# A change to a kernel

A Trainium2 kernel in raw Bass. Each change is traced through the code before it is run; then its result is given, and at the end why.

## The inputs

From the reference program:

~~~python
kernel_name = 'mk_flamingo_gated_d2_seqx_r4_6a0ac6'
~~~

The reference program's inputs, by name, type and shape:

~~~text
x: float32 [8, 512, 256]
ctx_1024: float32 [8, 512, 256]
mask_Bx1xS2_if1: int32 [8, 1, 512]
g_xattn: float32 [2]
g_ffn: float32 [2]
L0_xattn_wq: float32 [256, 256]
L0_xattn_bq: float32 [256]
L0_xattn_wk: float32 [256, 256]
L0_xattn_bk: float32 [256]
L0_xattn_wv: float32 [256, 256]
L0_xattn_bv: float32 [256]
L0_xattn_wo: float32 [256, 256]
L0_xattn_bo: float32 [256]
L0_ffn_wg: float32 [256, 8]
L0_ffn_fc1_w: float32 [8, 1024, 256]
L0_ffn_fc1_b: float32 [8, 1024]
L0_ffn_fc2_w: float32 [8, 1024, 256]
L0_ffn_fc2_b: float32 [8, 256]
L0_ffn_ln_gamma: float32 [256]
L0_ffn_ln_beta: float32 [256]
L1_xattn_q_map: float32 [256, 256]
L1_xattn_k_map: float32 [256, 256]
L1_xattn_v_map: float32 [256, 256]
L1_xattn_output_map: float32 [256, 256]
L1_ffn_weight: float32 [256, 256]
L1_ffn_bias: float32 [256]
~~~

## The kernel

This version passes the check below. Parts that the changes do not touch are left out, as marked.

~~~python
from contextlib import ExitStack
import concourse.bass as bass
from concourse import mybir
F32 = mybir.dt.float32
FP8 = mybir.dt.float8e4
BF16 = mybir.dt.bfloat16
F32R = mybir.dt.float32r
I32 = mybir.dt.int32
ACT = mybir.ActivationFunctionType
ALU = mybir.AluOpType
AX = mybir.AxisListType
ds = bass.ds
P = 128
B, SEQ, D = 8, 512, 256
TPB = SEQ // P
NT = B * TPB
N = B * SEQ
KD = D // P
# ... lines 19 to 27 left out
TILES = CHUNK // P
# ... lines 29 to 31 left out
HALF = P // 2
# ... lines 33 to 73 left out
def build(nc, a, out, stop=99):
    ctx = ExitStack()
    with ctx:
        S = Shared()
        S.nc, S.a, S.out, S.w = nc, a, out, {}
        S.sem = lambda name: ctx.enter_context(nc.semaphore(name))
        S.stage_sems, S.sems_ctx = [], ExitStack()
# ... lines 81 to 85 left out
        S.X = sb("X", [P, NT, D])
        S.BIG = sb("BIG", [P, NT, D])
        S.ident = sb("ident", [P, P])
        S.identb = sb("identb", [P, P], BF16)
        S.onesb = sb("onesb", [P, P], BF16)
        S.triu = sb("triu", [P, P], BF16)
        S.rank8 = sb("rank8", [P, E])
        S.half = sb("half", [P, TPB])
        S.tg = sb("tg", [P, 4])
        S.w0 = sb("w0", [P, 4, KD, D])
# ... lines 96 to 104 left out
        S.b1T = sb("b1T", [P, E * KF])
        S.idx = sb("idx", [P, 2, NT])
        S.gate = sb("gate", [P, 2, NT])
        S.logit = sb("logit", [P, NT, E])
        S.slot_get = sb("slot_get", [P, SLOTS], I32)
        S.slot_put = sb("slot_put", [P, SLOTS], I32)
        S.amax = sb("amax", [P, B - 1 + TPB])
        S.wscale, S.wrscale = sb("wscale", [P, 1]), sb("wrscale", [P, 1])
        S.wquant = sb("wquant", [P, KD, D], BF16)
        S.qs = [dram(f"qs{l}", (H, 2, DH, N)) for l in range(2)]
        S.ks = [dram(f"ks{l}", (H, 2, DH, N)) for l in range(2)]
        S.key_centre = [dram(f"key_centre{l}", (8, N)) for l in range(2)]
        S.query_centre = dram("query_centre", (8, SEQ))
        S.outs = [dram(f"outs{l}", (B * G, HG, 32, SEQ)) for l in range(2)]
        S.normed = dram("normed", (N, D))
        S.ytok = dram("ytok", (E * CAP + 2 * N, D))
# ... lines 121 to 138 left out
    S.stage_sems = []
def centre_rows(S):
    rows = S.BIG[0:B, 6 * TPB:8 * TPB, :].bitcast(F32R).rearrange("b (n t) d -> b n (t d)", n=4)
    return rows[:, 0:2, :], rows[:, 2, :], rows[:, 3, :]
def mask_buffer(S, b):
    first = 5 * TPB + (b % 2) * KD
    return S.BIG[:, first:first + KD, :].bitcast(I32).rearrange("p t d -> p (t d)")
def load_mask(S, e, b):
    e.dma_start(mask_buffer(S, b), S.a["mask_Bx1xS2_if1"][b, :, :].broadcast_to([P, SEQ])).then_inc(S.ld_m[b % 2], 16)
def context_buffer(S, b):
    return S.BIG[:, (b % 2) * TPB:(b % 2 + 1) * TPB, :]
def load_context(S, e, b, count):
    e.dma_start(context_buffer(S, b), S.a["ctx_1024"][ds(b, 1), :, :].rearrange("o (t p) c -> p (o t) c", p=P)).then_inc(count, 16)
def load_tokens(S, e, b0, b1, count):
    e.dma_start(S.X[:, b0 * TPB:b1 * TPB, :], S.a["x"][b0:b1, :, :].rearrange("b (t p) c -> p (b t) c", p=P)).then_inc(count, 16)
class Norm:
    def __init__(self, S, sb, sem, n="", sets=2):
        self.S, self.sets = S, sets
# ... lines 157 to 171 left out
    def power(self, e, b, j):
        if past((b + 1) * TPB):
            e.wait_ge(self.agg, (b + 1) * TPB)
        e.tensor_scalar(self.var[j][:, :], self.mv[j][:, :, 1], 1e-5, None, ALU.add).then_inc(self.vard, 1)
# ... lines 176 to 196 left out
    def activate(self, e, b, src, dst, on_gpsimd=True):
# ... lines 198 to 200 left out
        for t in range(TPB):
            e.activation(dst[:, t, :], src[:, t, :], ACT.Identity, bias=self.shift[j][:, t:t + 1],
                         scale=self.rstd[j][:, t:t + 1]).then_inc(self.normed, 1)
# ... lines 204 to 219 left out
        self.S, self.l, self.ctx = S, l, ExitStack()
# ... lines 221 to 254 left out
def max_products(e, banks, q, k, i):
    t, p = i // 2, i % 2
    for hh in range(2):
        at = slice(HALF * hh, HALF * (hh + 1))
        mm = e.matmul(banks[hh], q[at, p, t * P:(t + 1) * P], k[at, p, :], start=True, stop=True)
    return mm
def take_maxima(e, nmax, pair, i):
    t, p = i // 2, i % 2
    return e.tensor_reduce(nmax[:, :].rearrange("p (x y t) -> p x y t", x=2, y=2)[:, :, p, t], pair[:, :, :],
                           AX.X, ALU.max, negate=True)
def take_maxima_apart(e, nmax, banks, i):
    t, p = i // 2, i % 2
    for hh in range(2):
        last = e.tensor_reduce(nmax[:, :].rearrange("p (x y t) -> p x y t", x=2, y=2)[:, hh, p, t:t + 1], banks[hh],
                               AX.X, ALU.max, negate=True)
# ... lines 270 to 306 left out
def load_group(S, l, e, n, q, k, count, which):
    b, g = n // G, n % G
    at = slice(b * SEQ, (b + 1) * SEQ)
    lo, hi = CENTRE
    moves = [(k[lo:hi, :, :], S.key_centre[l][:, at].rearrange("s (o t) -> s o t", o=1).broadcast_to([hi - lo, 2, SEQ])),
             (q[lo:hi, :, :], S.query_centre[:, :].rearrange("s (o t) -> s o t", o=1).broadcast_to([hi - lo, 2, SEQ]))]
    for hh in range(2):
        r, heads = FIRST_ROW[hh], slice(g * HG + hh, (g + 1) * HG, 2)
        moves += [(k[r:r + 2 * DH, :, :], S.ks[l][heads, 0:2, :, at].rearrange("h s d t -> (s d) h t")),
                  (q[r + DH:r + 3 * DH, :, :], S.qs[l][heads, 0:2, :, at].rearrange("h s d t -> (s d) h t")),
                  (k[r + 2 * DH:r + 3 * DH, :, :], S.ks[l][heads, 0, :, at].rearrange("h d t -> d h t")),
                  (q[r:r + DH, :, :], S.qs[l][heads, 0, :, at].rearrange("h d t -> d h t"))]
# ... lines 319 to 329 left out
class Projection:
# ... lines 331 to 334 left out
    def cut_high(self, e, b, evictions):
# ... lines 336 to 338 left out
        e.activation(self.parts[b % self.depth][HI], self.full[:, :, :], ACT.Copy).then_inc(self.high, 1)
# ... lines 340 to 370 left out
def project(S):
    nc, a = S.nc, S.a
    S.values = values = Values(S, 0)
    S.inputs = inputs = Inputs(S, 0)
    ctx, sb, ps, sem = scope(S, "p")
    with ctx:
        cT = [sb(f"cT{p}", [P, KD, SEQ], F32R) for p in ("hi", "lo")]
        hn = S.BIG[:, 2 * TPB:3 * TPB, :]
        hT = [sb(f"hT{p}", [P, KD, SEQ], F32R) for p in ("hi", "lo")]
        mb = S.BIG[:, 4 * TPB:4 * TPB + KD, :].rearrange("p t d -> p (t d)")
# ... lines 381 to 389 left out
        full = S.BIG[:, 3 * TPB:4 * TPB, :].rearrange("p (k t) d -> p k (t d)", k=KD)
# ... lines 391 to 396 left out
        S.ld_c, S.ld_x = [sem(f"first_c{j}") for j in range(2)], [sem(f"ld_x{j}") for j in range(3)]
        S.ld_m, S.ld_small = [sem(f"ld_m{j}") for j in range(2)], sem("ld_small")
# ... lines 399 to 402 left out
        ld, st = sem("ld"), sem("st")
# ... lines 404 to 423 left out
        with nc.Block() as block:
            @block.sync
            def _(e):
# ... lines 427 to 446 left out
                for l, rows in ((0, mparts), (1, both(mzero))):
                    for r in (0, 6):
                        e.dma_start(S.key_centre[l][r:r + 2, :].rearrange("s (b t) -> b s t", b=B), rows.bitcast(F32)).then_inc(st, 16)
                    for r in (2, 4):
                        e.dma_start(S.key_centre[l][r:r + 2, :].rearrange("s (b t) -> b s t", b=B), both(mone).bitcast(F32)).then_inc(st, 16)
                for r, rows in ((0, mone), (2, mzero), (4, mzero), (6, mone)):
                    e.dma_start(S.query_centre[r:r + 2, :], rows[0:2, :].bitcast(F32)).then_inc(st, 16)
                for b in range(B):
                    if b == 2:
                        inputs.wait_first_stored(e)
                        e.wait_ge(st, 16 * 12)
# ... lines 458 to 572 left out
            def _(e):
                load_weight(e, 2, "L0_xattn_wv", ld_raw["v0"])
                load_weight(e, 0, "L0_xattn_wq", ld_raw["q0"])
                def high_weight(n, j):
                    e.wait_ge(tr, n + 1)
                    if j == "v0":
                        e.activation(w[j][HI], columns(pw[j]), ACT.Copy).then_inc(whi, 1)
                    else:
                        e.activation(dims_first(w[j][HI], True), dims_first(columns(pw[j]), False), ACT.Copy,
                                     scale=0.25 if j == "q0" else 1.0).then_inc(whi, 1)
                def high_context(b):
# ... lines 584 to 586 left out
                    e.activation(cT[HI][:, :, :], pC[:, :, :], ACT.Copy).then_inc(high_c, 1)
                def high_tokens(b):
# ... lines 589 to 591 left out
                    e.activation(hT[HI][:, :, :], pH[:, :, :], ACT.Copy).then_inc(high_h, 1)
                def normalise(b):
                    if b:
                        e.wait_ge(turned_h, b)
                    nb.activate(e, b, S.X[:, tiles(b), :], hn)
# ... lines 597 to 608 left out
                e.activation(bq4[:, :], S.w["bq"][:, :], ACT.Copy, scale=0.25).then_inc(one, 1)
                e.wait_ge(one, 1)
                normalise(0)
                for b in range(B):
# ... lines 613 to 617 left out
                    e.activation(values.of(b), by_head(as_tokens(v0_bank(b))), ACT.Copy).then_inc(v_taken, 1)
# ... lines 619 to 625 left out
                e.activation(S.w["wo0"], columns(pw["o0"]), ACT.Copy).then_inc(ev, 1)
                e.activation(S.b1T[:, :], pb, ACT.Copy).then_inc(ev, 1)
# ... lines 628 to 630 left out
            def _(e):
# ... lines 632 to 636 left out
                def stats(b):
# ... lines 638 to 641 left out
                    nb.stats(e, b, b % 2, S.X[:, tiles(b), :])
                def low_queries(b):
                    hi, lo = q0.parts[b % 2]
                    for t in range(KD):
                        e.wait_ge(q0.high, b * KD + t + 1)
                        e.scalar_tensor_tensor(out=lo[:, t, :], in0=q0_bank(b)[:, t, :], scalar=bq4[:, t:t + 1], in1=hi[:, t, :],
                                               op0=ALU.add, op1=ALU.subtract).then_inc(q0.low, 1)
# ... lines 649 to 671 left out
                e.tensor_scalar(mf[:, 0, :], mi, 0.0, -1.0, ALU.not_equal, ALU.add).then_inc(c.up(), 1)
# ... lines 673 to 686 left out
                for b in range(B):
# ... lines 688 to 694 left out
                    for t in range(KD):
                        e.scalar_tensor_tensor(out=k0.full[:, t, :], in0=k0_bank(b)[:, t, :], scalar=S.w["bk"][:, t:t + 1],
                                               in1=mb[:, :], op0=ALU.add, op1=ALU.mult).then_inc(k0.taken, 1)
# ... lines 698 to 717 left out
                e.tensor_tensor(S.w["bo_b"][:, :], S.w["bo_b"][:, :], pv, ALU.add).then_inc(widened, 1)
def out_rows(S, b, g):
    r, kd = (g % 2) * HALF, g // 2
    return S.BIG[r:r + HALF, b * TPB + kd * KD:b * TPB + (kd + 1) * KD, :].rearrange("p t d -> p (t d)")
def attended(S, b, k, t):
    return S.BIG[:, b * TPB + k * KD:b * TPB + (k + 1) * KD, :].rearrange("p t d -> p (t d)")[:, t * P:(t + 1) * P]
# ... lines 724 to 726 left out
class Division:
    ROWS = slice(0, EARLY_BATCHES * H), slice(EARLY_BATCHES * H, B * H)
    def __init__(self, S, l):
        self.S, self.ctx = S, ExitStack()
# ... lines 731 to 735 left out
        self.inverted, self.high, self.low, self.picked, self.spread, self.scaled = (
            S.sem(f"d{l}_{x}") for x in ("inverted", "high", "low", "picked", "spread", "scaled"))
# ... lines 738 to 744 left out
    def cut_high(self, e, part):
        e.wait_ge(self.inverted, part + 1)
        e.activation(self.parts[HI][self.ROWS[part], :], self.rec[self.ROWS[part], :], ACT.Copy).then_inc(self.high, 1)
# ... lines 748 to 754 left out
    def scale(self, e, src, b, k):
        rows = self.S.BIG[:, b * TPB + k * KD:b * TPB + (k + 1) * KD, :].rearrange("p t d -> p (t d)")
        e.wait_ge(self.spread, b * KD + k + 1)
        e.tensor_tensor(rows, rows, src[:, :], ALU.mult).then_inc(self.scaled, 1)
    def spread_rows(self, e, out, b, k):
# ... lines 760 to 764 left out
        rows = self.ROWS[EARLY] if b < EARLY_BATCHES else slice(0, P)
# ... lines 766 to 770 left out
def attention(S, l):
    nc = S.nc
    S.division = division = Division(S, l)
# ... lines 774 to 777 left out
    with ctx:
# ... lines 779 to 815 left out
        with nc.Block() as block:
# ... lines 817 to 851 left out
            def _(e):
# ... lines 853 to 871 left out
                for n in range(NG):
# ... lines 873 to 878 left out
                    if l == 0 and n % G == 1:
                        x = S.X[:, tiles(n // G), :]
                        e.tensor_tensor(x, x, over_tiles(S.w["bo_b"]), ALU.add).then_inc(added, 1)
# ... lines 882 to 885 left out
            def _(e):
# ... lines 887 to 891 left out
                def score_unit(n, i):
# ... lines 893 to 895 left out
                    for hh in range(2):
                        at = slice(HALF * hh, HALF * (hh + 1))
                        mm = e.matmul(score_bank(n * U + i, hh), k[j][at, p, t * P:(t + 1) * P], q[j][at, p, :],
                                      start=True, stop=True)
                    mm.then_inc(scored, 1)
                def values(n, t, half):
# ... lines 902 to 905 left out
                    at = slice(half * D, (half + 1) * D)
                    for h in range(HG):
                        mm = e.matmul(pout[32 * h:32 * h + VW, at], v[:, b * TPB + t, g * HG + h, :], pexp[t][:, h, at],
# ... lines 909 to 943 left out
            def _(e):
                def take_outputs(n):
# ... lines 946 to 948 left out
                    e.activation(osb[n % 2][:, :], pout[:, :], ACT.Copy).then_inc(taken, 1)
# ... lines 950 to 962 left out
            def _(e):
# ... lines 964 to 978 left out
                def quantise_weight():
# ... lines 980 to 997 left out
                    e.tensor_tensor(wa[:, :, :], wv[:, :, :], wm[:, :, :], ALU.add).then_inc(c.up(), 1)
# ... lines 999 to 1011 left out
                for b in range(SCALED_AHEAD):
                    for kd in range(KD):
                        division.scale(e, spread_bank(b, kd), b, kd)
def tiles(b):
    return ds(b * TPB, TPB)
# ... lines 1017 to 1033 left out
def route(S):
    nc, division = S.nc, S.division
    ctx, sb, ps, sem = scope(S, "r")
    with ctx:
# ... lines 1038 to 1041 left out
        pY = [ps(f"pY{j}", [P, TPB, D]) for j in range(2)]
# ... lines 1043 to 1047 left out
        yd, upd, trh, hte, hte_late, ld = (sem(x) for x in ("yd", "upd", "trh", "hte", "hte_late", "ld"))
        LAST_OUTPUT, ON_VECTOR = B - SCALED_AHEAD - 1, B - 2
        def turned(b):
            late = b - LAST_OUTPUT - 2
            return pH if late < 0 else pY[late % 2][:, :, :].rearrange("p t d -> p (t d)").rearrange("p (k q) -> p k q", k=KD)
# ... lines 1053 to 1057 left out
        with nc.Block() as block:
            @block.tensor
            def _(e):
                def spread(b, k):
                    e.wait_ge(division.scaled, b * KD + k)
                    division.spread_rows(e, pD, b, k)
                def output(b):
                    e.wait_ge(division.scaled, (b + 1) * KD)
                    if b >= 2:
                        e.wait_ge(upd, b - 1)
                    output_product(e, S, pY[b % 2], b, S.w["wo0"]).then_inc(yd, 1)
                def turn_normed(b):
# ... lines 1070 to 1075 left out
                    turn(e, S, turned(b), S.BIG[:, tiles(b), :]).then_inc(trh, 1)
                def logits(b):
# ... lines 1078 to 1081 left out
                    apply_weight(e, pL[:, tiles(b), :], hT[b % 2], S.w["wg"]).then_inc(ld, 1)
# ... lines 1083 to 1101 left out
            def _(e):
                def copy(out, src):
                    return e.activation(out, src, ACT.Copy)
                def normalise(b):
                    nb.activate(e, b, S.X[:, tiles(b), :], S.BIG[:, tiles(b), :])
# ... lines 1107 to 1115 left out
            def _(e):
# ... lines 1117 to 1120 left out
                for b in range(B):
                    nb.wait(e, b)
                    e.dma_start(S.normed[b * SEQ:(b + 1) * SEQ, :].rearrange("(t p) d -> p t d", p=P),
                                S.BIG[:, tiles(b), :]).then_inc(kept, 16)
# ... lines 1125 to 1132 left out
            def _(e):
                for i in range(B):
                    x = S.X[:, tiles(i), :]
                    e.wait_ge(yd, i + 1)
                    e.scalar_tensor_tensor(out=x, in0=pY[i % 2][:, :, :], scalar=S.tg[:, 0:1], in1=x,
                                           op0=ALU.mult, op1=ALU.add).then_inc(upd, 1)
                    if i and i + SCALED_AHEAD - 1 < B:
                        division.scale(e, pD, i + SCALED_AHEAD - 1, 1)
# ... lines 1141 to 1149 left out
                    if i + SCALED_AHEAD < B:
                        division.scale(e, pD, i + SCALED_AHEAD, 0)
# ... lines 1152 to 1154 left out
                e.tensor_reduce(lmax[:, :], pL[:, :, :], AX.X, ALU.max).then_inc(greatest, 1)
# ... lines 1156 to 1161 left out
def place(S):
# ... lines 1163 to 1166 left out
    S.fc = fc = ExpertWeights(S)
    S.gathered = [S.sem(f"e_gathered{j}") for j in range(2)]
    with ctx:
        onehot = sb("onehot", [P, 2, NT, E], BF16)
        loc = sb("loc", [P, 2, NT, E])
        sel, keep, at, t2, t3, c0, c1, place_of, key = (sb(x, [P, 2, NT]) for x in (
            "sel", "keep", "at", "t2", "t3", "c0", "c1", "place_of", "key"))
# ... lines 1174 to 1191 left out
        earlier, totals = sb("earlier", [P, NT], BF16), sb("totals", [P, 2 * E], BF16)
        before = sb("before", [P, 2, NT, E], BF16)
# ... lines 1194 to 1199 left out
        first_part = lambda w: (slice(None), w // 2, slice((w % 2) * 4 * P, ((w % 2) * 4 + 4) * P))
        quarter = lambda qq: (qq // 2, slice(qq % 2 * QT, (qq % 2 + 1) * QT))
        with nc.Block() as block:
# ... lines 1203 to 1231 left out
            def _(e):
                e.activation(ex[:, :, :], S.logit[:, :, :], ACT.Exp).then_inc(scalar_done, 1)
                e.wait_ge(ramps, 5)
                e.activation(tile_of[:, :, :], tile_ids[:, :].rearrange("p (t o) -> p t o", o=1).broadcast_to([P, NT, SLOTS]), ACT.Copy
                             ).then_inc(scalar_done, 1)
                for w in ("gamma_b", "beta_b"):
                    e.activation(S.w[w][:, :], S.w[w][:, :], ACT.Copy, scale=S.tg[:, 2:3])
                for w in range(fc.GROUPS):
                    e.wait_ge(fc.trw, w + 1)
                    e.activation(fc.w1T[0][HI][first_part(w)], first_turned[w][:, :, :], ACT.Copy).then_inc(fc.wte, 1)
                e.wait_ge(tabled, KEYED)
                for qq in range(QUARTERS):
# ... lines 1244 to 1246 left out
                    for src, wide, n in ((key, key_wide, SLOTS), (c0, c0_wide, P)):
                        v = src[:, kk, t]
                        e.activation(wide[qq % 2][:, :, :], v.rearrange("p (t o) -> p t o", o=1).broadcast_to(
                            [P, QT, n]), ACT.Copy).then_inc(scalar_done, 1)
                e.wait_ge(fc.ldw2, 16)
                for w in range(fc.GROUPS):
                    e.activation(fc.w2[0][:, 2 * w:2 * w + 2, HI, :], fc.raw[:, 2 * w:2 * w + 2, :], ACT.Copy).then_inc(fc.w2e, 1)
            @block.vector
            def _(e):
# ... lines 1256 to 1267 left out
                e.tensor_reduce(topr[:, 0, :], rank[:, :, :], AX.X, ALU.max).then_inc(c.up(), 1)
# ... lines 1269 to 1272 left out
                e.scalar_tensor_tensor(out=rest[:, :, :], in0=onehot[:, 0, :, :], scalar=-2.0, in1=ex[:, :, :],
                                       op0=ALU.mult, op1=ALU.add).then_inc(c.up(), 1)
                done()
                e.tensor_reduce(top[:, 1, :], rest[:, :, :], AX.X, ALU.max).then_inc(c.up(), 1)
# ... lines 1277 to 1281 left out
                e.tensor_reduce(topr[:, 1, :], rank[:, :, :], AX.X, ALU.max).then_inc(c.up(), 1)
# ... lines 1283 to 1291 left out
                e.tensor_reduce(top[:, 0, :], ex[:, :, :], AX.X, ALU.max).then_inc(c.up(), 1)
# ... lines 1293 to 1297 left out
                e.tensor_tensor(before[0:NT, 1, :, :], before[0:NT, 1, :, :], over_tile(totals[0:NT, 0:E]), ALU.add
                                ).then_inc(prefixed, 1)
                e.tensor_scalar(S.idx[:, :, :], topr[:, :, :], -1.0, float(E), ALU.mult, ALU.add).then_inc(c.up(), 1)
                e.tensor_reduce(lsum[:, :], ex[:, :, :], AX.X, ALU.add).then_inc(c.up(), 1)
# ... lines 1302 to 1304 left out
                e.tensor_reduce(sel[:, :, :], loc[:, :, :, :], AX.X, ALU.add).then_inc(c.up(), 1)
                done()
                e.tensor_scalar(t2[:, :, :], sel[:, :, :], 1.0 / P, -(P + 1) / (2.0 * P), ALU.mult, ALU.add).then_inc(c.up(), 1)
                e.tensor_scalar(at[:, :, :], sel[:, :, :], -1.0, None, ALU.add).then_inc(c.up(), 1)
                e.tensor_scalar(keep[:, :, :], sel[:, :, :], float(CAP + 1), None, ALU.is_lt).then_inc(c.up(), 1)
                done()
                e.tensor_scalar(t3[:, :, :], t2[:, :, :], 1.5 * 2.0 ** 23, None, ALU.add).then_inc(c.up(), 1)
                done()
                e.tensor_scalar(c1[:, :, :], t3[:, :, :], -1.5 * 2.0 ** 23, None, ALU.add).then_inc(c.up(), 1)
                done()
                e.scalar_tensor_tensor(out=place_of[:, :, :], in0=S.idx[:, :, :], scalar=float(CAP // P), in1=c1[:, :, :],
                                       op0=ALU.mult, op1=ALU.add).then_inc(c.up(), 1)
                e.scalar_tensor_tensor(out=c0[:, :, :], in0=c1[:, :, :], scalar=-float(P), in1=at[:, :, :],
                                       op0=ALU.mult, op1=ALU.add).then_inc(c.up(), 1)
                done()
                e.scalar_tensor_tensor(out=key[:, :, :], in0=place_of[:, :, :], scalar=1.0, in1=keep[:, :, :],
                                       op0=ALU.add, op1=ALU.mult).then_inc(tabled, 1)
# ... lines 1322 to 1326 left out
                e.tensor_tensor(gs[:, :], score[:, 0, :], score[:, 1, :], ALU.add).then_inc(c.up(), 1)
# ... lines 1328 to 1359 left out
                e.scalar_tensor_tensor(out=token[:, :], in0=held[:, :], scalar=float(P), in1=pS[:, 1, :],
                                       op0=ALU.mult, op1=ALU.add).then_inc(c.up(), 1)
# ... lines 1362 to 1366 left out
                e.tensor_tensor(lost[:, :], lost[:, :], second[:, :], ALU.add).then_inc(c.up(), 1)
                e.wait_ge(c.sem, c.k - 1)
                e.scalar_tensor_tensor(out=spare[:, :], in0=second[:, :], scalar=-(N - P) / P, in1=spare[:, :],
                                       op0=ALU.mult, op1=ALU.add).then_inc(c.up(), 1)
                e.wait_ge(c.sem, c.k - 1)
                e.scalar_tensor_tensor(out=S.slot_get[:, :], in0=token[:, :], scalar=-float(P), in1=lost[:, :],
                                       op0=ALU.add, op1=ALU.add).then_inc(c.up(), 1)
                e.wait_ge(c.sem, c.k - 1)
                e.scalar_tensor_tensor(out=S.slot_put[:, :], in0=token[:, :], scalar=float(E * CAP - P), in1=spare[:, :],
                                       op0=ALU.add, op1=ALU.add).then_inc(c.up(), 1)
# ... lines 1377 to 1394 left out
    S.sems_ctx = ExitStack()
# ... lines 1396 to 1403 left out
class ExpertWeights:
    GROUPS = 4
    def __init__(self, S):
        self.S, self.ctx = S, ExitStack()
# ... lines 1408 to 1445 left out
    def cut_fc2_low(self, e, n, x, w):
        m, at = n * self.GROUPS + w, slice(2 * w, 2 * w + 2)
        e.wait_ge(self.w2e, 2 * m + 1)
        e.tensor_tensor(self.w2[x][:, at, LO, :], self.raw[:, at, :], self.w2[x][:, at, HI, :], ALU.subtract).then_inc(self.w2e, 1)
    def cut_fc2(self, e, n, x, w):
# ... lines 1451 to 1453 left out
        at = slice(2 * w, 2 * w + 2)
        cut(e, self.w2[x][:, at, HI, :], self.w2[x][:, at, LO, :], self.raw[:, at, :], self.w2e,
# ... lines 1456 to 1463 left out
def experts(S):
    nc, a = S.nc, S.a
    ctx, sb, ps, sem = scope(S, "e")
    with ctx:
# ... lines 1468 to 1475 left out
        pY = [ps(f"pY{t}", [P, 2, D]) for t in range(TILES)]
        ldb = sem("ldb")
        S.first_context = sem("first_context")
# ... lines 1479 to 1482 left out
        S.yst = yst = sem("yst", keep=True)
# ... lines 1484 to 1491 left out
        turn_bank = lambda m, g: turned[:, :, :] if m or not g else pY[g][:, :, :].rearrange("p o d -> p (o d)").rearrange(
            "p (j q) -> p j q", q=P)
        with nc.Block() as block:
# ... lines 1495 to 1509 left out
            def _(e):
# ... lines 1511 to 1536 left out
                def output_tile(s, t):
                    f, x = s % KF, s // KF // NCH % 2
                    token = slice(t * P, (t + 1) * P)
                    e.matmul(pY[t][:, :, :], hid[s % 3][HI][:, token], w2[x][:, f, :, :], start=(f == 0), stop=False)
                    mm = e.matmul(pY[t][:, HI, :], hid[s % 3][LO][:, token], w2[x][:, f, HI, :],
# ... lines 1542 to 1578 left out
            def _(e):
                for s in range(STEPS):
# ... lines 1581 to 1595 left out
                    e.activation(hid[s % 3][HI][:, :], full[s % 2][:, :], ACT.Copy).then_inc(hi, 1)
            @block.vector
            def _(e):
# ... lines 1599 to 1604 left out
                def take_output(m):
                    def first(t):
                        e.wait_ge(down, m * TILES + t + 1)
                        e.tensor_tensor(y[:, t, :], pY[t][:, LO, :], b2[:, :], ALU.add).then_inc(summed, 1)
# ... lines 1609 to 1612 left out
                    for t in range(TILES):
# ... lines 1614 to 1616 left out
                        e.tensor_tensor(y[:, t, :], pY[t][:, HI, :], y[:, t, :], ALU.add).then_inc(ye, 1)
# ... lines 1618 to 1640 left out
            def _(e):
# ... lines 1642 to 1644 left out
                for m in range(CHUNKS):
                    if m < B:
                        x = S.X[:, tiles(m), :]
                        e.tensor_tensor(x, x, over_tiles(S.w["beta_b"]), ALU.add).then_inc(shifted, 1)
# ... lines 1649 to 1659 left out
        last = e.matmul(out[:, t, :], w[:, k, t * P:(t + 1) * P], src[:, k, :], start=(k == 0), stop=(k == KD - 1))
# ... lines 1661 to 1663 left out
        last = project_column(e, out, w, src, t)
    return last
def combine(S):
    nc = S.nc
    S.values = values = Values(S, 1)
    S.inputs = inputs = Inputs(S, 1)
    ctx, sb, ps, sem = scope(S, "c")
    with ctx:
        last = EARLY_GROUPS - 1
# ... lines 1673 to 1694 left out
        with nc.Block() as block:
# ... lines 1696 to 1729 left out
            def _(e):
# ... lines 1731 to 1737 left out
                for b in range(B):
                    x, acc = S.X[:, tiles(b), :], S.BIG[:, tiles(b), :]
                    for kk in range(2):
                        e.wait_ge(got[b % 2][kk], 16 * (b // 2 + 1))
                        for t in range(TPB):
                            e.scalar_tensor_tensor(out=acc[:, t, :], in0=yg[b % 2][:, kk, t, :],
                                                   scalar=S.gate[:, kk, ds(b * TPB + t, 1)], in1=acc[:, t, :],
                                                   op0=ALU.mult, op1=ALU.add).then_inc(added, 1)
# ... lines 1746 to 1753 left out
                    for t in range(TPB):
                        e.scalar_tensor_tensor(out=x[:, t, :], in0=acc[:, t, :], scalar=nb1.rstd[0][:, t:t + 1], in1=x[:, t, :],
                                               op0=ALU.mult, op1=ALU.add).then_inc(upd, 1)
# ... lines 1757 to 1826 left out
            def _(e):
                def take_context(b):
# ... lines 1829 to 1831 left out
                    e.activation(cT[b % 2][:, :, :], pC[:, :, :], ACT.Copy).then_inc(taken_c, 1)
                def take_keys(b):
# ... lines 1834 to 1836 left out
                    e.activation(k1.full[:, :, :], pK[:, :, :], ACT.Copy).then_inc(k1.taken, 1)
                    k1.cut_high(e, b, 1)
                def take_values(b):
                    e.wait_ge(v_done, b + 1)
                    e.activation(values.of(b), by_head(as_tokens(pK)), ACT.Copy).then_inc(v_taken, 1)
                def normalise(b):
# ... lines 1843 to 1845 left out
                    for t in range(TPB):
                        e.activation(hn[:, t, :], S.X[:, b * TPB + t, :], ACT.Identity, bias=shift[b % 2][:, t:t + 1],
                                     scale=nb2.rstd[b % 2][:, t:t + 1]).then_inc(nb2.normed, 1)
                def take_turned(b):
# ... lines 1850 to 1852 left out
                    e.activation(hT[:, :, :], pH[:, :, :], ACT.Copy).then_inc(hte, 1)
                def high_queries(b):
# ... lines 1855 to 1857 left out
                    e.activation(q1[b % 2][HI], pQ[:, :, :], ACT.Copy, scale=0.25).then_inc(q_high, 1)
# ... lines 1859 to 1904 left out
def add_bias(S, e, b):
    x = S.X[:, tiles(b), :]
    return e.tensor_tensor(x, x, over_tiles(S.w["fb_b"]), ALU.add)
def merge(S):
    nc, division = S.nc, S.division
    ctx, sb, ps, sem = scope(S, "m")
    with ctx:
        nb = Norm(S, sb, sem)
        nb.use_shift(sb, sem)
        pY = [ps(f"pY{j}", [P, TPB, D]) for j in range(2)]
        pD = [ps(f"pD{j}", [P, SEQ]) for j in range(KD)]
        pW = ps("pW", [P, KD, D], BF16)
        yd, upd, late, wtr, wte = (sem(x) for x in ("yd", "upd", "late", "wtr", "wte"))
        with nc.Block() as block:
            @block.tensor
            def _(e):
                def spread(b):
                    for k in range(KD):
                        if b > SCALED_AHEAD:
                            e.wait_ge(division.scaled, (b - 1) * KD + k + 1)
                        division.spread_rows(e, pD[k], b, k)
                def output(b):
                    e.wait_ge(division.scaled, (b + 1) * KD)
                    if b >= 2:
                        e.wait_ge(upd, b - 1)
                    output_product(e, S, pY[b % 2], b, S.w["wo1"]).then_inc(yd, 1)
# ... lines 1931 to 1933 left out
                        last = e.transpose(pW[:, k, t * P:(t + 1) * P], S.wquant[:, t, k * P:(k + 1) * P], S.identb[:, :])
                last.then_inc(wtr, 1)
                for b in range(B):
                    if b:
                        output(b)
                    if b + SCALED_AHEAD < B:
                        spread(b + SCALED_AHEAD)
            @block.scalar
            def _(e):
                e.wait_ge(wtr, 1)
                e.activation(quantised_weight(S), pW[:, :, :], ACT.Copy).then_inc(wte, 1)
                e.activation(S.w["fb_b"][:, :], S.w["fb_b"][:, :], ACT.Copy, scale=S.tg[:, 3:4])
                for b in range(B):
                    if b == B - 1:
                        e.wait_ge(late, 2)
                    nb.activate(e, b, S.X[:, tiles(b), :], S.BIG[:, tiles(b), :], b < B - 1)
                    if b == 0:
                        division.cut_high(e, LATE)
            @block.gpsimd
            def _(e):
                for b in range(B - 1):
                    nb.power_and_shift(e, b)
                    if b:
                        nb.wait(e, b - 1)
                        add_bias(S, e, b - 1)
                nb.wait(e, B - 3)
                e.wait_ge(late, 1)
                e.tensor_tensor(nb.rstd[(B - 1) % 2][:, :], nb.var[(B - 1) % 2][:, :], S.half[:, :], ALU.pow).then_inc(nb.powed, 1)
                nb.wait(e, B - 2)
                e.wait_ge(late, 2)
                add_bias(S, e, B - 2)
            @block.vector
            def _(e):
                def scale(b):
                    for k in range(KD):
                        division.scale(e, pD[k], b, k)
                def update(b):
                    x = S.X[:, tiles(b), :]
                    e.wait_ge(yd, b + 1)
                    e.scalar_tensor_tensor(out=x, in0=pY[b % 2][:, :, :], scalar=S.tg[:, 1:2], in1=x, op0=ALU.mult,
                                           op1=ALU.add).then_inc(upd, 1)
                    e.wait_ge(upd, b + 1)
                    if b >= 2:
                        nb.wait(e, b - 2)
                    nb.stats(e, b, b % 2, x)
                def greatest(b):
                    nb.wait(e, b)
                    e.tensor_reduce(S.amax[:, b:b + 1], S.BIG[:, tiles(b), :], AX.XY, ALU.max,
                                    apply_absolute_value=True)
                def last_variance():
                    j = (B - 1) % 2
                    e.wait_ge(nb.agg, B * TPB)
                    e.tensor_scalar(nb.var[j][:, :], nb.mv[j][:, :, 1], 1e-5, None, ALU.add).then_inc(late, 1)
                def last_shift():
                    j = (B - 1) % 2
                    e.wait_ge(nb.powed, B)
                    e.scalar_tensor_tensor(out=nb.shift[j][:, :], in0=nb.mv[j][:, :, 0], scalar=-1.0, in1=nb.rstd[j][:, :],
                                           op0=ALU.mult, op1=ALU.mult).then_inc(late, 1)
                def last_greatest():
                    for t in range(TPB):
                        n = (B - 1) * TPB + t
                        e.wait_ge(nb.normed, n + 1)
                        e.tensor_reduce(S.amax[:, B - 1 + t:B + t], S.BIG[:, n, :], AX.X, ALU.max,
                                        apply_absolute_value=True)
                for b in range(B):
                    update(b)
                    if b == 0:
                        division.invert(e, LATE)
                    if b == 1:
                        division.cut_low(e, LATE)
                    if b + SCALED_AHEAD < B:
                        scale(b + SCALED_AHEAD)
                    if b == B - 1:
                        last_variance()
                    if b:
                        greatest(b - 1)
                    if b == B - 1:
                        last_shift()
                last_greatest()
    S.division.ctx.close()
# ... lines 2014 to 2019 stand in the diff
    with ctx:
        am, scale, rscale, inv1, inv = (sb(x, [P, 1]) for x in ("am", "scale", "rscale", "inv1", "inv"))
        top, kept, rec, factor, ones = sb("top", [1, 1]), sb("kept", [1, 1]), sb("rec", [1, 1]), sb("factor", [1, 1]), sb("ones", [1, P])
        v = [sb(f"v{j}", [P, TPB, D]) for j in range(3)]
        near, halved, half_near = ([sb(f"{x}{j}", [P, TPB, D], FP8) for j in range(3)] for x in ("near", "halved", "half_near"))
        once, twice, minus_twice = (sb(x, [P, P], FP8) for x in ("once", "twice", "minus_twice"))
        vqT = [sb(f"vqT{j}", [P, KD, SEQ], BF16) for j in range(2)]
        o = [sb(f"o{j}", [P, TPB, D]) for j in range(2)]
        wqT = quantised_weight(S)
        pV = [ps(f"pV{j}", [P, KD, SEQ]) for j in range(2)]
        pY = [ps(f"pY{j}", [P, TPB, D]) for j in range(2)]
        pA, pB = pY[0][0:1, 0, 0:P], pY[1][:, 0, 0:1]
        turned, factored, oned = sem("turned"), sem("factored"), sem("oned")
        MOST, FACTOR, SCALE, INVERSE = 1, 5, 6, 9
        scaled, cut_near, cut_half, half_done, signed = (sem(x) for x in ("scaled", "cut_near", "cut_half", "half_done", "signed"))
        trv, vte, yd, fin = (sem(x) for x in ("trv", "vte", "yd", "fin"))
        st = [sem(f"st{j}") for j in range(2)]
        with nc.Block() as block:
# ... lines 2038 to 2048 stand in the diff
                for b in range(BIASED_EARLY, B):
# ... lines 2050 to 2105 stand in the diff
                e.wait_ge(factored, FACTOR)
                e.matmul(pB, ones[:, :], factor[:, :], start=True, stop=True).then_inc(turned, 1)
                e.wait_ge(signed, 3)
                turn_rounded(0)
                e.wait_ge(factored, SCALE)
                output(0)
                turn_rounded(1)
                for b in range(1, B):
                    if b + 1 < B:
                        turn_rounded(b + 1)
                    output(b)
# ... lines 2117 to 2138 stand in the diff
                e.tensor_reduce(top[:, :], pA, AX.X, ALU.max).then_inc(c.up(), 1)
                e.wait_ge(c.sem, c.k)
                e.tensor_scalar(kept[:, :], top[:, :], 1e-12, None, ALU.max).then_inc(c.up(), 1)
                e.wait_ge(c.sem, c.k)
                e.reciprocal(rec[:, :], kept[:, :]).then_inc(c.up(), 1)
                e.wait_ge(c.sem, c.k)
                e.tensor_scalar(factor[:, :], rec[:, :], FP8_MAX, None, ALU.mult).then_inc(c.up(), 1)
                e.wait_ge(turned, 2)
                e.tensor_copy(scale[:, :], pB).then_inc(c.up(), 1)
                e.wait_ge(c.sem, c.k)
                e.reciprocal(rscale[:, :], scale[:, :]).then_inc(c.up(), 1)
                e.wait_ge(c.sem, c.k)
                e.tensor_tensor(inv1[:, :], rscale[:, :], S.wrscale[:, :], ALU.mult).then_inc(c.up(), 1)
                e.wait_ge(c.sem, c.k)
                e.tensor_tensor(inv[:, :], inv1[:, :], S.tg[:, 3:4], ALU.mult).then_inc(c.up(), 1)
                near_part(0)
                half_near_part(0)
                near_part(1)
                half_near_part(1)
                e.wait_ge(factored, INVERSE)
                for b in range(2, B + 2):
                    if b < B:
                        near_part(b)
                        half_near_part(b)
                    if b - 2 >= BIASED_EARLY:
                        e.wait_ge(oned, b - BIASED_EARLY)
                    output(b - 2)
_INS = ['x', 'ctx_1024', 'mask_Bx1xS2_if1', 'g_xattn', 'g_ffn', 'L0_xattn_wq', 'L0_xattn_bq', 'L0_xattn_wk',
        'L0_xattn_bk', 'L0_xattn_wv', 'L0_xattn_bv', 'L0_xattn_wo', 'L0_xattn_bo', 'L0_ffn_wg', 'L0_ffn_fc1_w',
        'L0_ffn_fc1_b', 'L0_ffn_fc2_w', 'L0_ffn_fc2_b', 'L0_ffn_ln_gamma', 'L0_ffn_ln_beta', 'L1_xattn_q_map',
        'L1_xattn_k_map', 'L1_xattn_v_map', 'L1_xattn_output_map', 'L1_ffn_weight', 'L1_ffn_bias']
def kernel(**inputs):
    import numpy as _np
    import concourse.bacc as _bacc
    from concourse import mybir as _mybir
    from concourse.bass_utils import run_bass_kernel_spmd as _run
    nc = _bacc.Bacc("TRN2", target_bir_lowering=False, num_devices=1)
    arrays, args = {}, {}
    for name in _INS:
        v = _np.ascontiguousarray(inputs[name])
        arrays[f"in_{name}"] = v
        args[name] = nc.dram_tensor(f"in_{name}", v.shape, _mybir.dt.from_np(v.dtype), kind="ExternalInput").ap()
    out = nc.dram_tensor("out_x", (B, SEQ, D), _mybir.dt.float32, kind="ExternalOutput").ap()
    build(nc, args, out)
    r = _run(nc, [arrays], core_ids=[0])
    return r.results[0]["out_x"]
~~~

## The check

Each version is built for the chip and then run in the instruction-level simulator with its race detector on. The run must end, and the outputs must be finite and agree with the reference within bounds. A version can fail by a data race, a semaphore race, a deadlock, NaN or inf, wrong values, a read of memory that it has not written, or a refusal by the build. The simulator fills memory that was never written with NaN and refuses most reads of bytes that still belong to an earlier tile.

## Change 1, to the kernel above

~~~diff
--- before.py
+++ after.py
@@ -2014,6 +2014,16 @@
     S.inputs.ctx.close()
     S.values.ctx.close()
 EIGHTH = 128.0
+def pieces(b):
+    return 2 if b in (0, B - 1) else 1
+def upto(b, n=None):
+    return sum(pieces(x) for x in range(b)) + (pieces(b) if n is None else n)
+def piece_tiles(b, n):
+    width = TPB // pieces(b)
+    return range(n * width, (n + 1) * width)
+def piece(v, b, n):
+    t = piece_tiles(b, n)
+    return v[:, t[0]:t[-1] + 1, :]
 def quantise(S):
     nc = S.nc
     ctx, sb, ps, sem = scope(S, "q")
@@ -2038,11 +2048,12 @@
             @block.sync
             def _(e):
                 for b in range(B):
-                    e.wait_ge(fin, b + 1)
-                    e.dma_start(S.out[b:b + 1, :, :].rearrange("o (t p) d -> p (o t) d", p=P),
-                                o[b % 2][:, :, :]).then_inc(st[b % 2], 16)
+                    for n in range(pieces(b)):
+                        e.wait_ge(fin, upto(b, n + 1))
+                        e.dma_start(piece(S.out[b:b + 1, :, :].rearrange("o (t p) d -> p (o t) d", p=P), b, n),
+                                    piece(o[b % 2], b, n)).then_inc(st[b % 2], 16)
                 for j in range(2):
-                    e.wait_ge(st[j], 16 * (B // 2))
+                    e.wait_ge(st[j], 16 * (B // 2 + 1))
             @block.gpsimd
             def _(e):
                 e.memset(ones[:, :], 1.0).then_inc(oned, 1)
@@ -2050,56 +2061,63 @@
                     add_bias(S, e, b).then_inc(oned, 1)
             @block.scalar
             def _(e):
-                def scale_rows(b):
+                def scale_rows(b, n):
                     if b >= 3:
-                        e.wait_ge(cut_near, b - 2)
-                    e.activation(v[b % 3][:, :, :], S.BIG[:, tiles(b), :], ACT.Copy, scale=scale[:, 0:1]).then_inc(scaled, 1)
-                def halve(b):
-                    e.wait_ge(scaled, b + 1)
+                        e.wait_ge(cut_near, upto(b - 3))
+                    e.activation(piece(v[b % 3], b, n), piece(S.BIG[:, tiles(b), :], b, n), ACT.Copy, scale=scale[:, 0:1]
+                                 ).then_inc(scaled, 1)
+                def halve(b, n):
+                    e.wait_ge(scaled, upto(b, n + 1))
                     if b >= 3:
-                        e.wait_ge(trv, b - 2)
-                    e.activation(halved[b % 3][:, :, :], v[b % 3][:, :, :], ACT.Copy, scale=0.5, saturate=False).then_inc(half_done, 1)
+                        e.wait_ge(trv, upto(b - 3))
+                    e.activation(piece(halved[b % 3], b, n), piece(v[b % 3], b, n), ACT.Copy, scale=0.5, saturate=False
+                                 ).then_inc(half_done, 1)
                 def take_turned(b):
-                    e.wait_ge(trv, b + 1)
+                    e.wait_ge(trv, upto(b))
                     if b >= 2:
-                        e.wait_ge(yd, b - 1)
+                        e.wait_ge(yd, upto(b - 2))
                     e.activation(vqT[b % 2][:, :, :], pV[b % 2][:, :, :], ACT.Copy).then_inc(vte, 1)
                 for out, times in ((once, 1.0), (twice, 2.0), (minus_twice, -2.0)):
                     e.activation(out[:, :], S.identb[:, :], ACT.Copy, scale=times, saturate=False).then_inc(signed, 1)
                 e.wait_ge(factored, SCALE)
                 for b in range(2):
-                    scale_rows(b)
-                    halve(b)
+                    for n in range(pieces(b)):
+                        scale_rows(b, n)
+                        halve(b, n)
                 for b in range(B):
                     if b + 2 < B:
-                        scale_rows(b + 2)
+                        for n in range(pieces(b + 2)):
+                            scale_rows(b + 2, n)
                     take_turned(b)
                     if b + 2 < B:
-                        halve(b + 2)
+                        for n in range(pieces(b + 2)):
+                            halve(b + 2, n)
             @block.tensor
             def _(e):
                 def turn_rounded(b):
                     j = b % 3
-                    e.wait_ge(cut_near, b + 1)
-                    e.wait_ge(cut_half, b + 1)
-                    if b >= 2:
-                        e.wait_ge(vte, b - 1)
-                    for k in range(KD):
-                        for t in range(TPB):
-                            out, at = pV[b % 2][:, k, t * P:(t + 1) * P], slice(k * P, (k + 1) * P)
-                            e.matmul(out, near[j][:, t, at], once[:, :], start=True, stop=False)
-                            e.matmul(out, halved[j][:, t, at], twice[:, :], start=False, stop=False)
-                            last = e.matmul(out, half_near[j][:, t, at], minus_twice[:, :], start=False, stop=True)
-                    last.then_inc(trv, 1)
+                    for n in range(pieces(b)):
+                        e.wait_ge(cut_near, upto(b, n + 1))
+                        e.wait_ge(cut_half, upto(b, n + 1))
+                        if b >= 2:
+                            e.wait_ge(vte, b - 1)
+                        for k in range(KD):
+                            for t in piece_tiles(b, n):
+                                out, at = pV[b % 2][:, k, t * P:(t + 1) * P], slice(k * P, (k + 1) * P)
+                                e.matmul(out, near[j][:, t, at], once[:, :], start=True, stop=False)
+                                e.matmul(out, halved[j][:, t, at], twice[:, :], start=False, stop=False)
+                                last = e.matmul(out, half_near[j][:, t, at], minus_twice[:, :], start=False, stop=True)
+                        last.then_inc(trv, 1)
                 def output(b):
                     e.wait_ge(vte, b + 1)
-                    if b >= 2:
-                        e.wait_ge(fin, b - 1)
-                    for t in range(TPB):
-                        for k in range(KD):
-                            last = e.matmul(pY[b % 2][:, t, :], vqT[b % 2][:, k, t * P:(t + 1) * P], wqT[:, k, :], start=(k == 0),
-                                            stop=(k == KD - 1))
-                    last.then_inc(yd, 1)
+                    for n in range(pieces(b)):
+                        if b >= 2:
+                            e.wait_ge(fin, upto(b - 2))
+                        for t in piece_tiles(b, n):
+                            for k in range(KD):
+                                last = e.matmul(pY[b % 2][:, t, :], vqT[b % 2][:, k, t * P:(t + 1) * P], wqT[:, k, :], start=(k == 0),
+                                                stop=(k == KD - 1))
+                        last.then_inc(yd, 1)
                 e.wait_ge(factored, MOST)
                 e.transpose(pA, am[:, :], S.ident[:, :]).then_inc(turned, 1)
                 e.wait_ge(oned, 1)
@@ -2117,22 +2135,26 @@
             @block.vector
             def _(e):
                 def near_part(b):
-                    e.wait_ge(scaled, b + 1)
-                    if b >= 3:
-                        e.wait_ge(trv, b - 2)
-                    e.tensor_scalar(near[b % 3][:, :, :], v[b % 3][:, :, :], EIGHTH, -EIGHTH, ALU.min, ALU.max, saturate=False).then_inc(cut_near, 1)
+                    for n in range(pieces(b)):
+                        e.wait_ge(scaled, upto(b, n + 1))
+                        if b >= 3:
+                            e.wait_ge(trv, upto(b - 3))
+                        e.tensor_scalar(piece(near[b % 3], b, n), piece(v[b % 3], b, n), EIGHTH, -EIGHTH, ALU.min, ALU.max,
+                                        saturate=False).then_inc(cut_near, 1)
                 def half_near_part(b):
-                    e.wait_ge(half_done, b + 1)
-                    if b >= 3:
-                        e.wait_ge(trv, b - 2)
-                    e.tensor_scalar(half_near[b % 3][:, :, :], halved[b % 3][:, :, :], EIGHTH / 2, -EIGHTH / 2, ALU.min, ALU.max, saturate=False
-                                    ).then_inc(cut_half, 1)
+                    for n in range(pieces(b)):
+                        e.wait_ge(half_done, upto(b, n + 1))
+                        if b >= 3:
+                            e.wait_ge(trv, upto(b - 3))
+                        e.tensor_scalar(piece(half_near[b % 3], b, n), piece(halved[b % 3], b, n), EIGHTH / 2, -EIGHTH / 2,
+                                        ALU.min, ALU.max, saturate=False).then_inc(cut_half, 1)
                 def output(b):
-                    e.wait_ge(yd, b + 1)
-                    if b >= 2:
-                        e.wait_ge(st[b % 2], 16 * (b // 2))
-                    e.scalar_tensor_tensor(out=o[b % 2][:, :, :], in0=pY[b % 2][:, :, :], scalar=inv[:, 0:1], in1=S.X[:, tiles(b), :],
-                                           op0=ALU.mult, op1=ALU.add).then_inc(fin, 1)
+                    for n in range(pieces(b)):
+                        e.wait_ge(yd, upto(b, n + 1))
+                        if b >= 2:
+                            e.wait_ge(st[b % 2], 16 * (b // 2 + (b % 2 == 0)))
+                        e.scalar_tensor_tensor(out=piece(o[b % 2], b, n), in0=piece(pY[b % 2], b, n), scalar=inv[:, 0:1],
+                                               in1=piece(S.X[:, tiles(b), :], b, n), op0=ALU.mult, op1=ALU.add).then_inc(fin, 1)
                 c = Chain(factored)
                 e.tensor_reduce(am[:, :], S.amax[:, :], AX.X, ALU.max).then_inc(c.up(), 1)
                 e.wait_ge(turned, 1)
~~~

### Trace

1. The hunks in order.
- New helpers `pieces`, `upto`, `piece_tiles` and `piece`, which are pure Python.
- Sync: the store of `o[b % 2]` is split by piece, on `fin` and `st[j]`, and the final wait changes.
- Scalar: `scale_rows` and `halve` work per piece on `v`, `halved`, `scaled` and `half_done`; `take_turned` stays per batch with new counts on `trv` and `yd`.
- Tensor: `turn_rounded` and `output` run per piece, incrementing `trv` and `yd` per piece, on PSUM `pV` and `pY`.
- Vector: `near_part`, `half_near_part` and `output` run per piece, on `cut_near`, `cut_half` and `fin`, with a new `st` threshold.

2. The helper numbers, with B = 8 and TPB = 4. `pieces` gives 2,1,1,1,1,1,1,2. `upto(b)` gives 2,3,4,5,6,7,8,10 for b = 0..7. `upto(0,1)` = 1, `upto(0,2)` = 2, `upto(3,1)` = 5, `upto(7,1)` = 9, `upto(7,2)` = 10. `piece_tiles` gives range(0,2) and range(2,4) for batches 0 and 7, and range(0,4) otherwise. `v[:, t[0]:t[-1] + 1, :]` therefore slices 0:2, 2:4 or 0:4, in bounds and without overlap. Its argument `v` is local, so the list `v` in `quantise` is not disturbed.

3. Which semaphores count pieces? `scaled`, `half_done`, `cut_near`, `cut_half`, `trv`, `yd` and `fin` are incremented once per piece, ten in all. `vte` is still one per batch, eight in all. The waits on `vte` are `b - 1` in `turn_rounded` and `b + 1` in `output`, both in batches. Every printed wait on the other seven uses `upto`. No stale batch count remains.

4. Scalar, first trips. `scale_rows(0,0)` makes `scaled` 1; `halve(0,0)` waits for `upto(0,1)` = 1 and reads tiles 0:2 of `v[0]`; `scale_rows(0,1)` writes tiles 2:4 and makes it 2; `halve(0,1)` waits for 2. Batch 1 makes it 3. Middle trip, loop b = 1: `scale_rows(3,0)` overwrites `v[0]` after `cut_near` >= `upto(0)` = 2, so both vector reads are over. Could the engine's own `halve(0,·)` still be reading `v[0]`? The previous trip's `take_turned(0)` waited for `trv` >= 2, which follows `cut_half` 2, which follows `half_done` 2. That read is over. Last trip, loop b = 5: `scale_rows(7,0)` and `(7,1)` wait for `cut_near` 6, which is batch 4, the last user of `v[1]`. Correct.

5. `halve(b, n)` overwrites `halved[b % 3]` after `trv` >= `upto(b - 3)`. For b = 3 that is 2, both products of batch 0; for b = 7 it is 6, batch 4. The other reader, `half_near_part(b - 3)`, precedes `trv` through `cut_half`. The vector writes of `near` and `half_near` use the same thresholds, so none lands under a matmul.

6. Tensor, `turn_rounded(0)`. Piece 0 waits for `cut_near` 1 and `cut_half` 1 and reads tiles 0 and 1 of three buffers. `near` tiles 0:2 are covered by `cut_near` 1; `half_near` by `cut_half` 1; `halved` because `half_near_part` waited for `half_done` 1. Vector order is near(0,0), near(0,1), half(0,0), half(0,1), so counts map to pieces in order. Piece 1 waits for 2 and 2. For b = 7 the values are 9 and 10.

7. Does splitting spoil accumulation in `pV`? It is [P, 2, 512] fp32, two banks, bank = k. Piece 0 writes bank 0 tiles 0,1 and bank 1 tiles 0,1; piece 1 returns to bank 0 at tile 2 with `start=True`. The Trainium skill (PSUM) says such a matmul clears the bank's written bits, not its data, and harms only a group still open. Each three-matmul group ends before another begins, so tiles 0 and 1 keep their sums.

8. Does Scalar read `pV` while piece 1 is being written? `take_turned(b)` waits for `upto(b)`: 2 at b = 0, 10 at b = 7. It reads only after both pieces. Reuse by `turn_rounded(b + 2)` waits for `vte` >= b + 1, so the opposite direction is closed too.

9. `pY[b % 2]` is [P, 4, 256] fp32, 4 KiB: tiles 0,1 fill one 2 KiB bank and tiles 2,3 the next. `pV` and `pY` together are 4 × 4 KiB = 16 KiB, so each starts on a bank. In batches 0 and 7, Vector reads tiles 0:2 after `yd` 1 or 9 while TensorE writes tiles 2:4. A PSUM collision is defined by the skill per bank and quadrant; here the banks differ. Inside a piece, tile 1's start follows tile 0's finished group.

10. `pA` and `pB` alias `pY[0]` and `pY[1]` tile 0. `output(0)` follows `e.wait_ge(factored, SCALE)`; the sixth step of the chain is the copy from `pB`, after the read of `pA`. The order holds unchanged.

11. Reuse of `pY`: `output(b)` waits for `fin` >= `upto(b - 2)`: 2 at b = 2, 5 at b = 5, 7 at b = 7. Vector's tenth `fin` needs `yd` 10. Reuse of `vqT`: `take_turned(b)` waits for `yd` >= `upto(b - 2)`: 2 at b = 2, 7 at b = 7, after the last piece's matmuls.

12. Stores. `st[0]` gets batches 0 (two), 2, 4, 6: five DMAs, 80. `st[1]` gets 1, 3, 5, 7 (two): 80. The final wait is 16 * 5 = 80. Vector's wait for even b is 16 * (b // 2 + 1): 32 at 2, 48 at 4, 64 at 6, each the full sum so far. For odd b it is 16, 32, 48. All match.

13. Can a later DMA help meet an earlier threshold, as the skill's DMA page warns for shared semaphores? Both stores of batch 0 may be in flight together, but 32 needs all their increments, and batch 2's store waits for `fin` 4, after Vector's wait for 32. For batch 7, Vector's second wait for 48 may come while piece 0's store adds to `st[1]`; the first wait for 48 on the same queue already proved the earlier three stores complete, before `fin` 9 let that store issue. Piece 1 writes `o[1]` tiles 2:4, disjoint from the 0:2 being stored.

14. Deadlock at the end? Vector's loop trip 7 needs `scaled` 9 and 10, and `half_done` 9 and 10 after `take_turned(5)`, which needs `trv` 7 and `yd` 5. TensorE reaches `turn_rounded(5)` after `output(3)`, which needs `fin` 3, given at Vector's trip 3. `turn_rounded(5)` itself needs `cut_near` 7 and `cut_half` 7, from trip 5, and `vte` 4. `turn_rounded(7)` follows `output(5)`, needing `fin` 5 from trip 5. No cycle. At the start, nothing waits on both pieces before Scalar can issue the second.

15. Operands: FP8 pieces start at 512 bytes, fp32 at 2048, so alignment holds; partitions remain 128 from dim 0. The DRAM slice comes after the rearrange, on the (o t) dimension, and both sides have [128, 2, 256]. Buffer sizes do not grow.

16. Weighing: all counts agree and no fault has been found. The riskiest new access is Vector reading half of `pY` while TensorE fills the other half, closed by `e.wait_ge(yd, upto(b, n + 1))` with the halves in separate banks. The next is the paired stores on one `st`, closed by the full-sum thresholds. The forecast is a pass.

Verdict before the run: it passes the check (chance of passing: 94 in 100).

### Result

The version passed the check. It also gave the right result on a Trainium2 chip.

## Why change 1 passed

A near version failed with a data race:

~~~text
PsumBankConflict: PSUM bank conflict (core 0): Activation READ(q_pV0) and the earlier PE WRITE(q_pV0) both use PSUM bank 0, partitions 0-31, and nothing orders them: the earlier instruction is PE instruction #8413 and engine Activation is only synchronized with PE instructions through #8407.
Prior Instruction I-22008 :  PE Matmult out=[dt.float32@q_pV0_set+384:[[1024, 128], [1, 128]]] in=[dt.float8e4@q_minus_twice_set:[[128, 128], [1, 128]], dt.float8e4@q_half_near0_set+768:[[1024, 128], [1, 128]]] start_tensor_calc=False stop_tensor_calc=True tile_size=(128, 128) tile_position=(0, 0) 
[cut]
~~~

From that version to this one:

~~~diff
--- before.py
+++ after.py
@@ -2025,7 +2025,4 @@
     t = piece_tiles(b, n)
     return v[:, t[0]:t[-1] + 1, :]
-def turned_piece(v, b, n):
-    t = piece_tiles(b, n)
-    return v[:, :, t[0] * P:(t[-1] + 1) * P]
 def quantise(S):
     nc = S.nc
@@ -2077,9 +2074,8 @@
                                  ).then_inc(half_done, 1)
                 def take_turned(b):
-                    for n in range(pieces(b)):
-                        e.wait_ge(trv, upto(b, n + 1))
-                        if b >= 2:
-                            e.wait_ge(yd, upto(b - 2))
-                        e.activation(turned_piece(vqT[b % 2], b, n), turned_piece(pV[b % 2], b, n), ACT.Copy).then_inc(vte, 1)
+                    e.wait_ge(trv, upto(b))
+                    if b >= 2:
+                        e.wait_ge(yd, upto(b - 2))
+                    e.activation(vqT[b % 2][:, :, :], pV[b % 2][:, :, :], ACT.Copy).then_inc(vte, 1)
                 for out, times in ((once, 1.0), (twice, 2.0), (minus_twice, -2.0)):
                     e.activation(out[:, :], S.identb[:, :], ACT.Copy, scale=times, saturate=False).then_inc(signed, 1)
@@ -2105,5 +2101,5 @@
                         e.wait_ge(cut_half, upto(b, n + 1))
                         if b >= 2:
-                            e.wait_ge(vte, upto(b - 2))
+                            e.wait_ge(vte, b - 1)
                         for k in range(KD):
                             for t in piece_tiles(b, n):
@@ -2114,6 +2110,6 @@
                         last.then_inc(trv, 1)
                 def output(b):
+                    e.wait_ge(vte, b + 1)
                     for n in range(pieces(b)):
-                        e.wait_ge(vte, upto(b, n + 1))
                         if b >= 2:
                             e.wait_ge(fin, upto(b - 2))
~~~

The easiest place to break is `pV`, not `pY`. `pV` is `[P, KD, SEQ]` in fp32: 512 values, 2 KiB, one PSUM bank for each k. A piece of `turn_rounded` covers two tiles for both k, so both pieces of batches 0 and 7 write both banks. Piece 0's results share a bank with piece 1's writes, though the columns differ. The line `e.wait_ge(trv, upto(b))` makes Scalar wait for 2 in batch 0 and 10 in batch 7, so both pieces are finished before the read.

The near version waited `upto(b, n + 1)` and read `turned_piece(pV[b % 2], b, n)`. Its message fits: the write at `q_pV0_set+384` with `q_half_near0_set+768` is k = 0, tile 3. `q_pV0` with `half_near0` allows batches 0 and 6, and only batch 0 is split. Scalar was synchronized through #8407, likely the end of piece 0; six matmuls later is #8413, the end of tile 3 for k = 0.

The deciding rule is in the message (same bank, partitions 0-31, unordered) and in the Trainium skill on PSUM: collision goes by bank and quadrant, even at disjoint columns. `pY` may be read by halves because two tiles of 256 fp32 fill one bank, so its pieces lie in different banks. The near version on a chip: not run.

The trace in hindsight. The forecast was right. Step 8 decided it: Scalar "reads only after both pieces", with 2 and 10 recounted as correct. Step 7 had already set "bank = k" and both pieces returning to each bank, which is why that whole-batch wait is needed, though step 8 did not name the collision it prevents. Step 16 ranked the `pY` half reads as riskiest; step 9's separate banks hold there, and the run settles that doubt, as it does the `st` thresholds of steps 12 and 13 and the cycle question of step 14. No deciding step rested on left-out lines.

To carry over. When a PSUM producer is split into pieces and a reader on another engine waits per piece, work out which bank each piece falls in: the reader may start early only if the later pieces write other banks, or other 32-partition quadrants of its bank, or are themselves held back until its read is complete; otherwise it must wait for all pieces that share its bank and quadrant.
